# A change to a kernel

A Trainium2 kernel in raw Bass. Each change is traced through the code before it is run; then its result is given, and at the end why.

## The inputs

From the reference program:

~~~python
kernel_name = 'mk_adaln_attn_ffn_d2_seqx_r4_0f3c48'
~~~

The reference program's inputs, by name, type and shape:

~~~text
x: float32 [4, 512, 512]
fside_BxSxS_0: float32 [4, 512, 512]
cond_512: float32 [4, 128]
L0_cond_w: float32 [512]
L0_cond_u: float32 [512]
L0_attn_Wq: float32 [512, 512]
L0_attn_Wk: float32 [512, 512]
L0_attn_Wv: float32 [512, 512]
L0_attn_Wo: float32 [512, 512]
L0_attn_bo: float32 [512]
L0_cond2_w: float32 [512]
L0_cond2_u: float32 [512]
L0_ffn_rg_w: float32 [16, 512]
L0_ffn_ru_w: float32 [16, 512]
L0_ffn_extra_scale: float32 [16]
L0_ffn_extra_bias: float32 [16]
L0_ffn_Wg: float32 [16, 352, 512]
L0_ffn_Wu: float32 [16, 352, 512]
L0_ffn_Wd: float32 [16, 512, 352]
L0_ffn_Sg: float32 [704, 512]
L0_ffn_Su: float32 [704, 512]
L0_ffn_Sd: float32 [512, 704]
L1_cond_w: float32 [512]
L1_cond_u: float32 [512]
L1_attn_conv_w: float32 [512, 1, 4]
L1_attn_conv_b: float32 [512]
L1_attn_xproj_w: float32 [160, 512]
L1_attn_dtproj_w: float32 [512, 128]
L1_attn_dtproj_b: float32 [512]
L1_attn_A_log: float32 [512, 16]
L1_attn_D_skip: float32 [512]
L1_cond2_w: float32 [512]
L1_cond2_u: float32 [512]
L1_ffn_conv_w: float32 [512, 2]
L1_ffn_Wq: float32 [512, 256]
L1_ffn_Wk: float32 [512, 256]
L1_ffn_Wv: float32 [512, 512]
L1_ffn_Wg: float32 [512, 512]
L1_ffn_router_w: float32 [16, 32, 2]
L1_ffn_Wout: float32 [512, 512]
~~~

## The kernel

This version passes the check below. Parts that the changes do not touch are left out, as marked.

~~~python
from contextlib import ExitStack
import concourse.bass as bass
from concourse import mybir
F32 = mybir.dt.float32
I32 = mybir.dt.int32
U32 = mybir.dt.uint32
BF16 = mybir.dt.bfloat16
ALU = mybir.AluOpType
ACT = mybir.ActivationFunctionType
AX = mybir.AxisListType
ZERO = 1
P = 128
NB = 4
T = 512
C = 512
NC = C // P
NT = T // P
NK = NB * NC
NLAYER = 4
HEADS = 16
# ... lines 21 to 25 left out
EPS = 1e-5
# ... lines 27 to 33 left out
WBUF = 3
# ... lines 35 to 41 left out
        self.eng, self.sem, self.base, self.n = eng, sem, 0, 0
# ... lines 43 to 46 left out
    def sync(self):
        self.eng.wait_ge(self.sem, ZERO + self.base + self.n)
# ... lines 49 to 55 left out
def build(nc, io):
    ctx = ExitStack()
    with ctx:
        fresh = []
        def sem(name, stack=None):
            fresh.append((stack or ctx).enter_context(nc.semaphore(name)))
            return fresh[-1]
# ... lines 63 to 67 left out
                def _(sp):
                    for s in fresh:
                        sp.sem_inc(s, ZERO)
            fresh.clear()
        def sb(name, shape, dt=F32, stack=None):
            return (stack or ctx).enter_context(nc.sbuf_tensor(name, shape, dt))
# ... lines 74 to 78 left out
                def _(sp):
                    for s in held:
                        sp.sem_clear(s)
            stack.close()
        X = sb("X", [P, NK * T])
# ... lines 84 to 92 left out
        G_dram = nc.dram_tensor("G_scratch", [NLAYER * NK, P, T], F32, kind="Internal").ap()
# ... lines 94 to 125 left out
        def wkv_vector(dve, m, s, lk, own, euv_here=False, direct=False):
# ... lines 127 to 217 left out
                def _(pool):
                    pool.memset(ones[:], 1.0).then_inc(c_pool, 1)
                    pool.memset(ident[:], 0.0).then_inc(c_pool, 1)
                    pool.wait_ge(c_pool, ZERO + 2)
                    pool.affine_select(out=ident[:], in_=ident[:], compare_op=ALU.not_equal, fill=1.0, base=0,
                                       pattern=[[-1, P]], channel_multiplier=1).then_inc(c_pool, 1)
                    with pool.Fori(0, FIRST // 2) as i:
                        for s in range(2):
                            wkv_gpsimd(pool, i, s)
                @block.tensor
                def _(pe):
                    pe.wait_ge(c_pool, ZERO + 1)
                    pe.wait_ge(c_in, ZERO + 48)
                    pe.matmul(psum[0][:, 0:NB], ones[:], condT[:], start=True, stop=True).then_inc(c_pe, 1)
                @block.scalar
                def _(act):
                    act.wait_ge(c_pe, ZERO + 1)
                    act.activation(tf[:], psum[0][:, 0:NB], ACT.Sigmoid).then_inc(c_act, 1)
                    act.activation(ew[:], wst[:], ACT.Exp).then_inc(c_act, 1)
                    act.wait_ge(c_act, ZERO + 2)
                    act.activation(dcy[:], ew[:], ACT.Exp, scale=-1.0).then_inc(c_act, 1)
                    with act.Fori(0, FIRST // 2) as i:
                        for s in range(2):
                            wkv_scalar(act, i, s)
# ... lines 242 to 277 left out
        attention(nc, io, {**locals(), "sem": stage_sem, "pair": lambda n: [stage_sem(n + "0"), stage_sem(n + "1")]})
# ... lines 279 to 282 left out
def attention(nc, io, g):
    sb, sem, pair, X, ident, psum, G_dram = (g[k] for k in ("sb", "sem", "pair", "X", "ident", "psum", "G_dram"))
    wk_own, banks = g["wk_own"], g["banks"]
    ps_s, ps_t, ps_p, ps_c = psum[0:4], psum[4:6], psum[6], psum[7]
# ... lines 287 to 290 left out
    BUNCH = [[(0, 1, 2, 3)], [(0, 1), (2, 3)], [(0,), (1,), (2,), (3,)], [(0,), (1,), (2,), (3,)]]
# ... lines 292 to 303 left out
    def projected(x):
        b, s = x // ROW, x % ROW
        kind, row, part = [("q", b, 1), ("k", b, 1), ("o", b - 1, 0), ("o", b - 1, 1), ("o", b - 1, 2), ("o", b - 1, 3),
# ... lines 307 to 320 left out
    with ExitStack() as st:
        g["wkv_buffers"](st, "a")
        zeros = sb("zeros", [P, C], stack=st)
        wq, wk, wv, wo = (sb(f"at_w{n}", [P, NC, C], stack=st) for n in "qkvo")
# ... lines 325 to 337 left out
        rb = sb("rb", [P, T], stack=st)
# ... lines 339 to 363 left out
        with nc.Block() as block:
# ... lines 365 to 399 left out
            def _(pool):
                pool.memset(mask[:], 0.0).then_inc(a_mask, 1)
                pool.memset(zeros[:], 0.0).then_inc(a_mask, 1)
                pool.wait_ge(a_mask, ZERO + 2)
                pool.affine_select(out=mask[:], in_=mask[:], compare_op=ALU.is_ge, fill=MASKED, base=0,
                                   pattern=[[-1, P]], channel_multiplier=1).then_inc(a_mask, 1)
                for j in range(TILES):
                    g["wkv_gpsimd"](pool, *tile_at(j)[:2])
            @block.tensor
            def _(pe):
                def product(kind, b, part, out):
                    rc = r[b % 2]
# ... lines 412 to 417 left out
                def project(x):
                    kind, b, part = projected(x)
                    n = use_no[kind, b, part]
                    if n:
                        pe.wait_ge(a_pf, ZERO + n)
                    else:
                        pe.wait_ge(a_hf, ZERO + 1)
                    if kind == "o":
                        if b == 0 and part == 0:
                            pe.wait_ge(a_w[3], ZERO + 16)
                        pe.wait_ge(a_cn, ZERO + b * NHG + NHG)
                    else:
                        pe.wait_ge(a_r, ZERO + b + 1)
                    product(kind, b, part, ps_p[:]).then_inc(a_pr, 1)
# ... lines 432 to 472 left out
                def context(x):
                    grp, qt = x // NT, x % NT
                    b, hg = grp // NHG, grp % NHG
                    last = len(BUNCH[qt]) - 1
# ... lines 477 to 520 left out
            def _(act):
# ... lines 522 to 524 left out
                def evict(x):
                    kind, b, part = projected(x)
                    if kind == "o":
                        return
                    act.wait_ge(a_pr, ZERO + use_no[kind, b, part] + 1)
                    grp = b * NHG + part
                    if kind == "q":
                        act.activation(qT[grp % 2][:], ps_p[:], ACT.Copy, scale=float(DH) ** -0.5).then_inc(a_pf, 1)
                    elif kind == "k":
                        act.activation(kT[grp % 2][:], ps_p[:], ACT.Copy).then_inc(a_pf, 1)
                    else:
                        act.wait_ge(a_pv, ZERO + (b - 1) * ROW)
                        act.activation(v[b % 2][:, part, :], ps_p[:], ACT.Copy).then_inc(a_pf, 1)
# ... lines 538 to 549 left out
                def sigmoid(b):
                    if b >= 2:
                        act.wait_ge(a_pr, ZERO + use_no["k", b - 2, NHG - 1] + 1)
                    act.activation(r[b % 2][:].rearrange("p c t -> p (c t)"), X[:, b * NC * T:(b + 1) * NC * T],
                                   ACT.Sigmoid).then_inc(a_sig, 1)
# ... lines 555 to 565 left out
                def turned(x):
                    for i, heads in enumerate(BUNCH[x % NT]):
                        q, w = turn_no[x, i], slot_no[x, i]
                        if w >= RING:
                            act.wait_ge(a_pv, ZERO + slot_step[w - RING] + 1)
                        act.wait_ge(a_t, ZERO + q + 1)
                        n = len(heads) * (x % NT + 1) * P
                        act.activation(probT[w % RING][:, 0:n], ps_t[q % 2][:, 0:n], ACT.Copy).then_inc(a_te, 1)
# ... lines 574 to 599 left out
            def _(dve):
                own = Steps(dve, wk_own)
                own.n = FIRST * g["WKV_OWN"]
                def gated(b):
                    dve.wait_ge(a_g, ZERO + b * 16 + 16)
                    dve.wait_ge(a_sig, ZERO + b + 1)
                    rc = r[b % 2][:].rearrange("p c t -> p (c t)")
# ... lines 607 to 642 left out
                def add(b, m, bank):
                    xk = X[:, (b * NC + m) * T:(b * NC + m + 1) * T]
                    return dve.scalar_tensor_tensor(xk, bank, bo[:, m:m + 1], xk, ALU.add, ALU.add)
# ... lines 646 to 681 left out
def experts(nc, io, g):
    sb, sem, pair, X, ident, psum, G_dram = (g[k] for k in ("sb", "sem", "pair", "X", "ident", "psum", "G_dram"))
# ... lines 684 to 686 left out
    with ExitStack() as keep:
# ... lines 688 to 713 left out
        with ExitStack() as st:
# ... lines 715 to 726 left out
            before = sb("before", [P, P], stack=st)
# ... lines 728 to 743 left out
            with nc.Block() as block:
                @block.sync
                def _(sp):
# ... lines 747 to 758 left out
                    sp.dma_start(ebias[:], io["ebias"].to_broadcast([P, E])).then_inc(m_in, 16)
                    sp.dma_start(escale[:], io["escale"].to_broadcast([P, E])).then_inc(m_in, 16)
# ... lines 761 to 850 left out
                def _(act):
                    for b in range(NB):
                        if b >= 2:
                            act.wait_ge(m_r, ZERO + b - 1)
                        act.activation(sig[b % 2][:], X[:, b * NC * T:(b + 1) * NC * T], ACT.Sigmoid).then_inc(m_sig, 1)
                    def shared(b, copies):
                        for j, (_, n) in enumerate(SJ):
                            p, m = j % 2, b * (NSJ // 2) + j // 2
                            act.wait_ge(s_gu[p], ZERO + m + 1)
                            act.activation(ssl[p][0:n, :], ps_g[p][0:n, :], ACT.Silu).then_inc(s_sl[p], 1)
                            if copies:
                                act.activation(suu[p][0:n, :], ps_u[p][0:n, :], ACT.Copy).then_inc(s_sl[p], 1)
                    shared(0, True)
                    for t in range(TT):
                        p = t % 2
                        act.wait_ge(m_t[p], ZERO + t // 2 + 1)
                        act.activation(rtok[:, t, :], ps_t[p][:], ACT.Copy).then_inc(m_te[p], 1)
# ... lines 868 to 876 left out
                def _(dve):
# ... lines 878 to 903 left out
                    dve.tensor_tensor(S["s"], S["t0"], over_e(rt1["m"]), ALU.subtract).then_inc(m_d, 1)
# ... lines 905 to 970 left out
        GW, DW = NC * I, len(IJ) * C
        with ExitStack() as st:
            g["wkv_buffers"](st, "b")
            wg = sb("wg", [P, WBUF * GW], stack=st)
# ... lines 975 to 986 left out
            with nc.Block() as block:
                @block.sync
                def _(sp):
                    def load(n, m, q):
                        sp.wait_ge(b_tx[q % 2], ZERO + m)
                        sp.dma_start(xg[q][:], Xe[bass.ds(n * P, P)]).then_inc(b_x[q], 16)
# ... lines 993 to 1020 left out
                    for p in range(2):
                        sp.wait_ge(b_st[p], ZERO + 16 * NBLK // 2)
                        sp.wait_ge(g["wk_store"][p], ZERO + 16 * 2 * NK)
                @block.gpsimd
                def _(pool):
                    def load(e, s, first=False):
# ... lines 1027 to 1048 left out
                def _(pe):
# ... lines 1050 to 1056 left out
                    def gate(n, m, p, par):
# ... lines 1058 to 1107 left out
                def _(act):
# ... lines 1109 to 1112 left out
                    def evict_y(n, m, p):
                        act.wait_ge(b_y, ZERO + n + 1)
                        act.wait_ge(b_st[p], ZERO + m * 16)
                        act.activation(ys[p][:], ps_y[:], ACT.Copy).then_inc(b_ye, 1)
                    def body(i, tiles, first=False, last=False):
                        for q in range(UN):
                            n, m, p = i * UN + q, i * 2 + q // 2, q % 2
                            act.wait_ge(b_gate[p], ZERO + m + 1)
                            act.activation(sl[p][:], ps_g[p][:, 0:I], ACT.Silu).then_inc(b_sl[p], 1)
# ... lines 1122 to 1171 left out
def state_space(nc, io, g):
    sb, sem, pair, X, ident, psum, G_dram = (g[k] for k in ("sb", "sem", "pair", "X", "ident", "psum", "G_dram"))
    C_dram = nc.dram_tensor("C_scratch", [NS, T], F32, kind="Internal").ap()
    RING = 4
    TAPS = 4
# ... lines 1177 to 1198 left out
    SCALED = 2
    quarter = [slice(q * 32, q * 32 + 32) for q in range(P // 32)]
    v_in, v_c, v_sig, v_r, v_wf, v_cst, v_du, v_dl, v_a, v_dg = (
        sem(n) for n in ("v_in", "v_c", "v_sig", "v_r", "v_wf", "v_cst", "v_du", "v_dl", "v_a", "v_dg"))
# ... lines 1203 to 1212 left out
    with ExitStack() as st:
# ... lines 1214 to 1229 left out
        taps = sb("v_taps", [P, NC, TAPS], stack=st)
# ... lines 1231 to 1241 left out
        with nc.Block() as block:
            @block.sync
            def _(sp):
                sp.dma_start(taps[:], io["taps"]).then_inc(v_in, 16)
                sp.dma_start(cvec[:], io["cvec"]).then_inc(v_in, 16)
                sp.dma_start(xw[:], io["xprojT"].rearrange("(c p) n -> p c n", p=P)).then_inc(v_in, 16)
                sp.dma_start(dw[:], io["dtprojT"]).then_inc(v_in, 16)
                sp.dma_start(alog[:], io["alog"]).then_inc(v_in, 16)
# ... lines 1250 to 1267 left out
            def _(pool):
# ... lines 1269 to 1281 left out
                halves = [slice(0, NC // 2), slice(NC // 2, NC)]
                def delta_of(b):
                    pool.wait_ge(v_wf, ZERO + use_no["dl", b, NC - 1] + 1)
                    pool.wait_ge(v_ln, ZERO + b + 1)
                    for part in halves:
                        ins = pool.tensor_tensor(delta[b % 2][:, part, :], relu[:, part, :], delta[b % 2][:, part, :], ALU.add)
                    ins.then_inc(v_dl, 1)
                def product(b):
                    pool.wait_ge(v_dl, ZERO + b + 1)
                    for part in halves:
                        ins = pool.tensor_tensor(du[:, part, :], delta[b % 2][:, part, :], u[b][:, part, :], ALU.mult)
                    ins.then_inc(v_du, 1)
# ... lines 1294 to 1298 left out
                for m in range(ALL):
# ... lines 1300 to 1303 left out
                    for half in range(2):
                        two = slice(half * 2, half * 2 + 2)
                        pool.wait_ge(v_h, ZERO + m * NC + half * 2 + 2)
# ... lines 1307 to 1316 left out
            def _(pe):
# ... lines 1318 to 1332 left out
                def convolve(b, c):
                    pe.wait_ge(v_r, ZERO + b + 1)
                    for j in range(TAPS):
                        for r in range(NC):
                            mm = pe.matmul(ps_w[quarter[r], :], diag[quarter[c], r, j, :],
                                           R[quarter[c], b * NC + r, j:j + T], start=j == 0, stop=j == TAPS - 1)
                    return mm
                def project_dt(b):
                    pe.wait_ge(v_wf, ZERO + use_no["cv", b, NC - 1] + 1)
# ... lines 1342 to 1439 left out
            def _(act):
                def sigmoid(b):
                    act.wait_ge(d_x, ZERO + (b + 1) * NT)
                    if b:
                        act.wait_ge(v_r, ZERO + b)
                    act.activation(sig[:].rearrange("p c t -> p (c t)"), X[:, b * NC * T:(b + 1) * NC * T], ACT.Sigmoid
                                   ).then_inc(v_sig, 1)
# ... lines 1447 to 1450 left out
                def softplus(b, c):
# ... lines 1452 to 1455 left out
                    act.activation(d, ps_w[:], ACT.Abs, bias=cvec[:, 1, c:c + 1]).then_inc(v_soft, 1)
                    act.activation(relu[:, c, :], ps_w[:], ACT.Relu, bias=cvec[:, 1, c:c + 1]).then_inc(v_wf, 1)
                    act.wait_ge(v_soft, ZERO + i * 2 + 1)
                    act.activation(d, d, ACT.Exp, scale=-1.0).then_inc(v_soft, 1)
                def logarithm(b):
                    act.wait_ge(v_soft, ZERO + (b + 1) * NC * 2)
                    act.activation(delta[b % 2][:], delta[b % 2][:], ACT.Ln, bias=1.0).then_inc(v_ln, 1)
# ... lines 1463 to 1488 left out
                def row(b):
                    act.wait_ge(v_wf, ZERO + use_no["du", b, NT - 1] + 1)
                    for n in range(NS):
# ... lines 1492 to 1494 left out
                        for tt in range(SCALED):
                            act.activation(scaled[m % 2][:, tt, :], duT[b % 2][:, tt, :], ACT.Copy,
                                           scale=bT[b % 2][:, tt, n:n + 1])
                        for tt in range(SCALED, NT):
                            ins = act.activation(bd[m % 2][:, tt - SCALED, :], ident[:], ACT.Copy,
                                                 scale=bT[b % 2][:, tt, n:n + 1])
                        ins.then_inc(v_bd, 1)
# ... lines 1502 to 1512 left out
                        if m == 2:
                            sigmoid(NB - 1)
                            act.wait_ge(v_sig, ZERO + NB)
                            act.activation(sig[:], sig[:], ACT.Copy, scale=g["tfs"][:, NB - 1:NB]).then_inc(v_sig, 1)
# ... lines 1517 to 1519 left out
                act.activation(A[:], aexp[:], ACT.Copy, scale=-1.0).then_inc(v_a, 1)
                act.wait_ge(v_a, ZERO + 2)
                sigmoid(0)
                for t in range(TT):
                    for use in FRONT.get(t, []):
                        take(*use)
                    if t == 7:
                        sigmoid(1)
                    elif t == 11:
                        sigmoid(2)
                for b in range(NB):
                    row(b)
            @block.vector
            def _(dve):
                def row_of(b, c):
                    return X[:, (b * NC + c) * T:(b * NC + c + 1) * T]
                def add(t):
                    p, b = t % NT, t // NT
                    at = X[:].rearrange("p (k t) -> p k t", k=NK)[:, b * NC:b * NC + NC, p * P:p * P + P]
                    dve.wait_ge(d_done[p], ZERO + b + 1)
                    dve.tensor_tensor(at, at, ps_y[p][:].rearrange("p (c t) -> p c t", c=NC), ALU.add).then_inc(d_x, 1)
# ... lines 1541 to 1591 left out
                for c in range(NC):
                    for j in range(TAPS):
                        dve.tensor_scalar(diag[:, c, j, :], eye[:], taps[:, c, j:j + 1], None, ALU.mult
# ... lines 1595 to 1597 left out
                for t in range(TT):
# ... lines 1599 to 1605 left out
                    elif t == 9:
                        gated(1)
                    elif t == 12:
                        delta_of(0)
                        product(0)
                    elif t == 13:
                        gated(2)
                for b in range(NB):
                    row(b)
                take(NB - 1)
def linear_attention(nc, io, g):
    sb, sem, pair, X, ident, psum, G_dram = (g[k] for k in ("sb", "sem", "pair", "X", "ident", "psum", "G_dram"))
# ... lines 1618 to 1627 stand in the diff
    with ExitStack() as st:
# ... lines 1629 to 1641 stand in the diff
        oT = sb("f_oT", [P, NC, L * P], stack=st)
# ... lines 1643 to 1671 stand in the diff
                    if t + 2 < JT:
                        load(t + 2)
                    sp.wait_ge(f_out, ZERO + t * NC + NC)
# ... lines 1675 to 1698 stand in the diff
                            mm = pe.transpose(ps_t[l % 2][:, c * P:c * P + P], o[:, l, c * P:c * P + P], ident[:])
                        mm.then_inc(f_t[l % 2], 1)
                    for p in range(2):
                        pe.wait_ge(f_te[p], ZERO + t * 2 + 2)
                    for m in range(NC):
                        if t or m >= 2:
                            pe.wait_ge(f_out, ZERO + t * NC + m - 1)
                        for c in range(NC):
# ... lines 1707 to 1718 stand in the diff
                    if t:
                        act.wait_ge(f_cv, ZERO + t * 2 * NC)
                    act.activation(r[:], X[:].rearrange("p (k t) -> p k t", k=NK)[:, :, t * P:t * P + P], ACT.Sigmoid
# ... lines 1722 to 1763 stand in the diff
                    for l in range(L):
# ... lines 1765 to 1779 stand in the diff
                    own.sync()
                def convolve(t):
                    dve.wait_ge(f_g, ZERO + t * 16 + 16)
                    dve.wait_ge(f_sig, ZERO + t + 1)
# ... lines 1784 to 1792 stand in the diff
                    dve.wait_ge(f_cv, ZERO + t * 2 * NC + NC)
                    for c in range(NC):
                        dve.scalar_tensor_tensor(cv[:, NC + c::NC, :], r[:, c:NK - NC:NC, :], taps[:, c, 0:1],
                                                 cv[:, NC + c::NC, :], ALU.mult, ALU.add).then_inc(f_cv, 1)
                def add(t, m):
                    dve.wait_ge(f_w[m % 2], ZERO + t * 2 + m // 2 + 1)
                    if m == 0 and t:
                        dve.wait_ge(f_st, ZERO + t * 16)
# ... lines 1801 to 1881 stand in the diff
    hk = C // 2 // HEADS
    inv = (1.0 / 10000.0 ** (np.arange(0, hk, 2, dtype=np.float32) / hk)).astype(np.float32)
    a = np.arange(NB, dtype=np.float32)[:, None] * inv[None, :]
    return np.stack([np.cos(a), np.sin(a)]).astype(np.float32).reshape(1, -1)
def prepare(inputs):
    import numpy as np
    n = {k: np.asarray(v) for k, v in inputs.items()}
    def tiles(a):
        return np.ascontiguousarray(a.reshape(NB, T, NC, P).transpose(0, 2, 3, 1).reshape(NK, P, T))
    def columns(a):
        return np.ascontiguousarray(a.reshape(-1, P).T)
    inner = np.arange(C).reshape(NC, NC, 32).transpose(1, 0, 2).reshape(C)
    names = ["L0_cond", "L0_cond2", "L1_cond", "L1_cond2"]
    return {
# ... lines 1896 to 1907 left out
        "taps": np.ascontiguousarray(n["L1_attn_conv_w"].reshape(NC, P, 4).transpose(1, 0, 2)),
        "cvec": columns(np.stack([n["L1_attn_conv_b"], n["L1_attn_dtproj_b"], n["L1_attn_D_skip"]])[:, inner]).reshape(P, 3, NC),
        "alog": np.ascontiguousarray(n["L1_attn_A_log"][inner].reshape(NC, P, NS).transpose(1, 0, 2)),
        "Wqk": np.ascontiguousarray(np.concatenate([n["L1_ffn_Wq"], n["L1_ffn_Wk"]], 1)),
        "fWv": n["L1_ffn_Wv"], "fWg": n["L1_ffn_Wg"], "fWout": n["L1_ffn_Wout"],
        "ftaps": np.ascontiguousarray(n["L1_ffn_conv_w"].reshape(NC, P, 2).transpose(1, 0, 2)),
        "fr": np.ascontiguousarray(n["L1_ffn_router_w"].reshape(C, 2).T).reshape(1, 2 * C),
        "cs": rotary(),
# ... lines 1916 to 1919 left out
def kernel(**inputs):
# ... lines 1921 to 1925 left out
    io = {k: nc.dram_tensor("in_" + k, a.shape, mybir.dt.from_np(a.dtype), kind="ExternalInput").ap()
          for k, a in arrays.items()}
    io["out"] = nc.dram_tensor("out", (NK, P, T), F32, kind="ExternalOutput").ap()
    build(nc, io)
    got = run(nc, [{"in_" + k: a for k, a in arrays.items()}], core_ids=[0]).results[0]["out"]
    return np.ascontiguousarray(got.reshape(NB, NC, P, T).transpose(0, 3, 1, 2).reshape(NB, T, C))
~~~

## The check

Each version is built for the chip and then run in the instruction-level simulator with its race detector on. The run must end, and the outputs must be finite and agree with the reference within bounds. A version can fail by a data race, a semaphore race, a deadlock, NaN or inf, wrong values, a read of memory that it has not written, or a refusal by the build. The simulator fills memory that was never written with NaN and refuses most reads of bytes that still belong to an earlier tile. The race detector takes semaphore waits and drains, with what follows from them, as order. Queue order serves between TensorE's matmuls and transposes, except in the row-tile case below; on another engine it does not order a compute instruction's write after an earlier compute instruction's read, whatever the distance. It also counts as data races, when nothing orders them, two engines on one PSUM bank and 32-partition quadrant, reads included; two matmuls from different row tiles of one tiling mode into one bank and quadrant; and two Pool instructions in which different Q7 cores both read or both write the same 16 partitions, the cores being counted from each operand's start partition. A wait on an engine's compute instruction covers its earlier compute instructions. Most reads of SBUF or PSUM bytes last written under another tensor's name are refused, padding included.

## Change 1, to the kernel above

~~~diff
--- before.py
+++ after.py
@@ -1618,10 +1618,13 @@
     L = NB
     DK = C // 2
     HK, HV = DK // HEADS, C // HEADS
+    JT = T // P
+    USES = ["d"] + ["v"] * L + ["k"] * L + ["g"] * L
+    ROUTER, VALUES, KEYS, GATES, END = 0, 1, 1 + L, 1 + 2 * L, 1 + 3 * L
     f_in, f_g, f_sig, f_r, f_cv, f_xs, f_own, f_o, f_std, f_sc, f_d, f_st, f_var, f_out = (
         sem(n) for n in ("f_in", "f_g", "f_sig", "f_r", "f_cv", "f_xs", "f_own", "f_o", "f_std", "f_sc", "f_d",
                          "f_st", "f_var", "f_out"))
-    f_p, f_pf = ([sem(f"{n}{j}") for j in range(4)] for n in ("f_p", "f_pf"))
+    f_p, f_pf, f_w2 = (sem(n) for n in ("f_p", "f_pf", "f_w2"))
     f_wt = [sem(f"f_wt{j}") for j in range(4)]
     f_t, f_te, f_w = (pair(n) for n in ("f_t", "f_te", "f_w"))
     g["start"]()
@@ -1629,13 +1632,10 @@
         wqk, wv, wg, wo = (sb(f"f_w{n}", [P, NC, C], stack=st) for n in ("qk", "v", "g", "o"))
         gt = sb("f_gt", [P, NK, P], stack=st)
         r = sb("f_rt", [P, NK, P], stack=st)
-        cv = sb("f_conv", [P, NK, P], stack=st)
-        xs = sb("f_xst", [P, NK, P], stack=st)
-        qk = [sb(f"f_qk{j}", [P, L, 2 * DK], stack=st) for j in range(2)]
-        v = [sb(f"f_v{j}", [P, L, C], stack=st) for j in range(2)]
+        xs = [sb(f"f_xst{j}", [P, NK, P], stack=st) for j in range(2)]
+        qk = [sb(f"f_qk{j}", [P, L, 2 * DK], stack=st) for j in range(3)]
+        v = [sb(f"f_v{j}", [P, L, C], stack=st) for j in range(3)]
         gate = [sb(f"f_gate{j}", [P, L, C], stack=st) for j in range(2)]
-        ra = sb("f_ra", [P, L, 2 * HEADS, HK // 2], stack=st)
-        rb = sb("f_rb", [P, L, 2 * HEADS, HK // 2], stack=st)
         rot = sb("f_rot", [P, L, 2 * HEADS, HK], stack=st)
         vw = sb("f_vw", [P, L, C], stack=st)
         o = sb("f_ot", [P, L, C], stack=st)
@@ -1643,29 +1643,33 @@
         xo = sb("f_xo", [P, NK, P], stack=st)
         cs = sb("f_cs", [P, 2, L, HK // 2], stack=st)
         taps = sb("f_taps", [P, NC, 2], stack=st)
-        rr = sb("f_rr", [P, 2, C], stack=st)
-        rd = sb("f_rd", [P, C], stack=st)
+        w2 = sb("f_w2t", [P, NC, HEADS], stack=st)
         eps = sb("f_eps", [P, 1], stack=st)
+        dd = [sb(f"f_dd{j}", [P, L * HEADS], stack=st) for j in range(3)]
         tiny = {n: sb(f"f_{n}", [P, L * HEADS], stack=st) for n in
-                ("dd", "ad", "sel", "sc_", "cnt", "rc", "fl", "mu", "var_", "std_", "rs")}
-        same = sb("f_same", [P, L, L, HEADS], stack=st)
+                ("ad", "sel", "sc_", "cnt", "rc", "fl", "mu", "var_", "std_", "rs")}
+        earlier = sb("f_earlier", [P, L, L, HEADS], stack=st)
         dots = sb("f_dots", [P, L, L, HEADS], stack=st)
         ps_p, ps_t, ps_w = psum[0:4], psum[4:6], psum[6:8]
-        JT = T // P
+        rr = o[:, 0:2, :]
+        rd = oT[:, 0, :]
+        halves = vw[:].rearrange("p l c -> p (l c)")
+        ra, rb = (halves[:, j * L * DK:(j + 1) * L * DK].rearrange("p (l h d) -> p l h d", l=L, d=HK // 2) for j in range(2))
+        same = vw[:, L - 1, DK:].rearrange("p (l m h) -> p l m h", l=L, m=L)
         with nc.Block() as block:
             @block.sync
             def _(sp):
-                sp.dma_start(taps[:], io["ftaps"]).then_inc(f_in, 16)
-                sp.dma_start(cs[:].rearrange("p a l d -> p (a l d)"), io["cs"].to_broadcast([P, 2 * L * HK // 2])
-                             ).then_inc(f_in, 16)
-                sp.dma_start(rr[:].rearrange("p a c -> p (a c)"), io["fr"].to_broadcast([P, 2 * C])).then_inc(f_in, 16)
                 def load(t):
                     if t:
                         sp.wait_ge(f_r, ZERO + t * L)
                     sp.dma_start(gt[:], G_dram[3 * NK:4 * NK].rearrange("k p t -> p k t")[:, :, t * P:t * P + P]
                                  ).then_inc(f_g, 16)
                 load(0)
-                for i, (w, n) in enumerate(((wqk, "Wqk"), (wv, "fWv"), (wg, "fWg"), (wo, "fWout"))):
+                sp.dma_start(taps[:], io["ftaps"]).then_inc(f_in, 16)
+                sp.dma_start(cs[:].rearrange("p a l d -> p (a l d)"), io["cs"].to_broadcast([P, 2 * L * HK // 2])
+                             ).then_inc(f_in, 16)
+                sp.dma_start(rr.rearrange("p a c -> p (a c)"), io["fr"].to_broadcast([P, 2 * C])).then_inc(f_in, 16)
+                for i, (w, n) in enumerate(((wv, "fWv"), (wqk, "Wqk"), (wg, "fWg"), (wo, "fWout"))):
                     sp.dma_start(w[:], io[n].rearrange("(c p) n -> p c n", p=P)).then_inc(f_wt[i], 16)
                 load(1)
                 for t in range(JT):
@@ -1675,24 +1679,44 @@
                     sp.dma_start(io["out"].rearrange("k p t -> p k t")[:, :, t * P:t * P + P], xo[:]
                                  ).then_inc(f_st, 16)
                 sp.wait_ge(f_st, ZERO + 16 * JT)
+            @block.gpsimd
+            def _(pool):
+                pool.memset(dots[:], 0.0).then_inc(f_w2, 1)
+                pool.memset(earlier[:], 1.0).then_inc(f_w2, 1)
+                for l in range(L - 1):
+                    if l == 0:
+                        pool.wait_ge(f_w2, ZERO + 2)
+                    pool.memset(earlier[:, l, l + 1:, :], 0.0).then_inc(f_w2, 1)
             @block.tensor
             def _(pe):
-                def project(t):
-                    pe.wait_ge(f_xs, ZERO + t + 1)
+                def project(t, first, stop):
+                    if first == 0:
+                        pe.wait_ge(f_xs, ZERO + t + 1)
+                    x = xs[t % 2]
+                    for use in range(first, stop):
+                        i = t * END + use
+                        if t == 0 and use in (ROUTER, VALUES, KEYS, GATES):
+                            if use == ROUTER:
+                                pe.wait_ge(f_w2, ZERO + L + 2)
+                            else:
+                                pe.wait_ge(f_wt[use // L], ZERO + 16)
+                        if i >= 4:
+                            pe.wait_ge(f_pf, ZERO + i - 3)
+                        ps = ps_p[i % 4]
+                        if USES[use] == "d":
+                            for l in range(L):
+                                for c in range(NC):
+                                    mm = pe.matmul(ps[:, l * HEADS:(l + 1) * HEADS], x[:, l * NC + c, :], w2[:, c, :],
+                                                   start=c == 0, stop=c == NC - 1)
+                        else:
+                            w, l = {"v": wv, "k": wqk, "g": wg}[USES[use]], (use - 1) % L
+                            for c in range(NC):
+                                mm = pe.matmul(ps[:], x[:, l * NC + c, :], w[:, c, :], start=c == 0, stop=c == NC - 1)
+                        mm.then_inc(f_p, 1)
+                def output(t):
                     for l in range(L):
-                        for j, w in enumerate((wqk, wv, wg)):
-                            use = l * 3 + j
-                            if not (t or l):
-                                pe.wait_ge(f_wt[j], ZERO + 16)
-                            if t or use >= 4:
-                                pe.wait_ge(f_pf[use % 4], ZERO + t * 3 + use // 4)
-                            for c in range(NC):
-                                mm = pe.matmul(ps_p[use % 4][:], xs[:, l * NC + c, :], w[:, c, :],
-                                               start=c == 0, stop=c == NC - 1)
-                            mm.then_inc(f_p[use % 4], 1)
-                def output(t):
-                    pe.wait_ge(f_o, ZERO + t + 1)
-                    for l in range(L):
+                        if l % 2 == 0:
+                            pe.wait_ge(f_o, ZERO + t * 2 + l // 2 + 1)
                         if t or l >= 2:
                             pe.wait_ge(f_te[l % 2], ZERO + t * 2 + l // 2)
                         for c in range(NC):
@@ -1707,12 +1731,15 @@
                             mm = pe.matmul(ps_w[m % 2][:], wo[:, c, m * P:m * P + P], oT[:, c, :],
                                            start=c == 0, stop=c == NC - 1)
                         mm.then_inc(f_w[m % 2], 1)
-                project(0)
+                project(0, ROUTER, END)
+                project(1, ROUTER, END)
                 pe.wait_ge(f_wt[3], ZERO + 16)
-                for t in range(JT):
-                    if t + 1 < JT:
-                        project(t + 1)
-                    output(t)
+                for t in range(2, JT):
+                    project(t, ROUTER, GATES)
+                    output(t - 2)
+                    project(t, GATES, END)
+                output(JT - 2)
+                output(JT - 1)
             @block.scalar
             def _(act):
                 def sigmoid(t):
@@ -1722,42 +1749,38 @@
                                    ).then_inc(f_sig, 1)
                 def silu(t):
                     act.wait_ge(f_cv, ZERO + (t + 1) * 2 * NC)
-                    act.activation(xs[:], cv[:], ACT.Silu).then_inc(f_xs, 1)
-                def evict(t, use):
-                    l, j = use // 3, use % 3
-                    act.wait_ge(f_p[use % 4], ZERO + t * 3 + use // 4 + 1)
-                    if use == 0 and t >= 2:
-                        act.wait_ge(f_o, ZERO + t - 1)
-                    ps = ps_p[use % 4]
-                    if j == 0:
-                        act.activation(qk[t % 2][:, l, 0:DK], ps[:, 0:DK], ACT.Silu)
-                        ins = act.activation(qk[t % 2][:, l, DK:], ps[:, DK:], ACT.Copy)
-                    elif j == 1:
-                        ins = act.activation(v[t % 2][:, l, :], ps[:], ACT.Copy)
-                    else:
-                        ins = act.activation(gate[t % 2][:, l, :], ps[:], ACT.Silu)
-                    ins.then_inc(f_pf[use % 4], 1)
-                sigmoid(0)
-                silu(0)
-                sigmoid(1)
-                for use in range(3 * L):
-                    evict(0, use)
-                silu(1)
-                for t in range(JT):
-                    for use in range(3 * L):
-                        if t + 1 < JT:
-                            evict(t + 1, use)
-                        if use == 3 and t + 2 < JT:
-                            sigmoid(t + 2)
-                        if use == 5:
-                            act.wait_ge(f_d, ZERO + t * 2 + 1)
-                            act.activation(tiny["sc_"][:], tiny["ad"][:], ACT.Sigmoid).then_inc(f_sc, 1)
-                        if use == 8:
-                            act.wait_ge(f_d, ZERO + t * 2 + 2)
-                            act.activation(vw[:], o[:], ACT.Square).then_inc(f_sc, 1)
-                            act.wait_ge(f_var, ZERO + t + 1)
-                            act.activation(tiny["std_"][:], tiny["var_"][:], ACT.Sqrt, bias=eps[:], scale=1.0 / HV
-                                           ).then_inc(f_std, 1)
+                    act.activation(xs[t % 2][:], xs[t % 2][:], ACT.Silu).then_inc(f_xs, 1)
+                def evict(t, first, stop):
+                    for use in range(first, stop):
+                        i = t * END + use
+                        act.wait_ge(f_p, ZERO + i + 1)
+                        if use == ROUTER and t >= 3:
+                            act.wait_ge(f_o, ZERO + (t - 2) * 2)
+                        if use == GATES and t >= 2:
+                            act.wait_ge(f_o, ZERO + (t - 1) * 2)
+                        ps, l = ps_p[i % 4], (use - 1) % L
+                        if USES[use] == "d":
+                            ins = act.activation(dd[t % 3][:], ps[:, 0:L * HEADS], ACT.Copy)
+                        elif USES[use] == "k":
+                            act.activation(qk[t % 3][:, l, 0:DK], ps[:, 0:DK], ACT.Silu)
+                            ins = act.activation(qk[t % 3][:, l, DK:], ps[:, DK:], ACT.Copy)
+                        elif USES[use] == "v":
+                            ins = act.activation(v[t % 3][:, l, :], ps[:], ACT.Copy)
+                        else:
+                            ins = act.activation(gate[t % 2][:, l, :], ps[:], ACT.Silu)
+                        ins.then_inc(f_pf, 1)
+                def score(t):
+                    act.wait_ge(f_d, ZERO + t * 3 + 1)
+                    act.activation(tiny["sc_"][:], tiny["ad"][:], ACT.Sigmoid).then_inc(f_sc, 1)
+                def squares(t):
+                    for half in range(2):
+                        act.wait_ge(f_d, ZERO + t * 3 + half + 2)
+                        two = slice(half * 2, half * 2 + 2)
+                        act.activation(vw[:, two, :], o[:, two, :], ACT.Square).then_inc(f_sc, 1)
+                    act.wait_ge(f_var, ZERO + t + 1)
+                    act.activation(tiny["std_"][:], tiny["var_"][:], ACT.Sqrt, bias=eps[:], scale=1.0 / HV
+                                   ).then_inc(f_std, 1)
+                def turned(t):
                     if t:
                         for p in range(2):
                             act.wait_ge(f_w[p], ZERO + t * 2)
@@ -1765,15 +1788,40 @@
                         act.wait_ge(f_t[l % 2], ZERO + t * 2 + l // 2 + 1)
                         act.activation(oT[:, :, l * P:l * P + P], ps_t[l % 2][:].rearrange("p (c t) -> p c t", c=NC),
                                        ACT.Copy).then_inc(f_te[l % 2], 1)
-                    if t + 2 < JT:
-                        silu(t + 2)
+                sigmoid(0)
+                silu(0)
+                sigmoid(1)
+                evict(0, ROUTER, VALUES)
+                silu(1)
+                evict(0, VALUES, GATES)
+                score(0)
+                evict(0, GATES, END)
+                sigmoid(2)
+                evict(1, ROUTER, KEYS)
+                silu(2)
+                evict(1, KEYS, KEYS + 2)
+                squares(0)
+                evict(1, KEYS + 2, END)
+                score(1)
+                evict(2, ROUTER, KEYS)
+                sigmoid(3)
+                evict(2, KEYS, GATES)
+                turned(0)
+                silu(3)
+                squares(1)
+                evict(2, GATES, END)
+                score(2)
+                evict(3, ROUTER, GATES)
+                turned(1)
+                squares(2)
+                evict(3, GATES, END)
+                score(3)
+                turned(2)
+                squares(3)
+                turned(3)
             @block.vector
             def _(dve):
                 own = Steps(dve, f_own)
-                dve.wait_ge(f_in, ZERO + 48)
-                own(dve.memset(eps[:], EPS))
-                own(dve.tensor_tensor(rd[:], rr[:, 1, :], rr[:, 0, :], ALU.subtract))
-                own.sync()
                 K = {k: x[:] for k, x in tiny.items()}
                 def do(ins):
                     own(ins)
@@ -1784,9 +1832,12 @@
                     for l in range(L):
                         x, y = r[:, l * NC:(l + 1) * NC, :], gt[:, l * NC:(l + 1) * NC, :]
                         dve.scalar_tensor_tensor(x, x, g["tfs"][:, l:l + 1], y, ALU.mult, ALU.mult).then_inc(f_r, 1)
-                    if t:
-                        dve.wait_ge(f_xs, ZERO + t)
+                    if t >= 2:
+                        dve.wait_ge(f_p, ZERO + (t - 1) * END)
+                    if t == 0:
+                        dve.wait_ge(f_in, ZERO + 48)
                     dve.wait_ge(f_r, ZERO + t * L + L)
+                    cv = xs[t % 2]
                     for c in range(NC):
                         dve.tensor_scalar(cv[:, c::NC, :], r[:, c::NC, :], taps[:, c, 1:2], None, ALU.mult
                                           ).then_inc(f_cv, 1)
@@ -1801,81 +1852,119 @@
                     dve.tensor_tensor(xo[:, m::NC, :],
                                       X[:].rearrange("p (k t) -> p k t", k=NK)[:, m::NC, t * P:t * P + P],
                                       ps_w[m % 2][:].rearrange("p (l t) -> p l t", l=L), ALU.add).then_inc(f_out, 1)
+                def router():
+                    dve.wait_ge(f_in, ZERO + 48)
+                    own(dve.memset(eps[:], EPS))
+                    do(dve.tensor_tensor(rd, rr[:, 1, :], rr[:, 0, :], ALU.subtract))
+                    dve.wait_ge(f_wt[0], ZERO + 16)
+                    do(dve.tensor_tensor(vw[:], wv[:], rd.rearrange("p (o c) -> p o c", o=1).to_broadcast([P, NC, C]),
+                                         ALU.mult))
+                    dve.wait_ge(f_w2, ZERO + L + 1)
+                    dve.tensor_reduce(w2[:].rearrange("p c h -> p (c h)"),
+                                      vw[:].rearrange("p c (h d) -> p (c h) d", d=HV), AX.X, ALU.add).then_inc(f_w2, 1)
                 def attend(t):
-                    V, QK = v[t % 2], qk[t % 2]
-                    for j in range(4):
-                        dve.wait_ge(f_pf[j], ZERO + t * 3 + 3)
-                    do(dve.tensor_tensor(vw[:], V[:], rd[:].rearrange("p (o c) -> p o c", o=1).to_broadcast([P, L, C]),
-                                         ALU.mult))
-                    do(dve.tensor_reduce(K["dd"], vw[:].rearrange("p l (h d) -> p (l h) d", d=HV), AX.X, ALU.add))
-                    own(dve.tensor_scalar(K["sel"], K["dd"], 0.0, None, ALU.is_gt))
-                    dve.scalar_tensor_tensor(K["ad"], K["dd"], -1.0, K["dd"], ALU.mult, ALU.max).then_inc(f_d, 1)
-                    if t:
-                        add(t - 1, 1)
+                    V, QK = v[t % 3], qk[t % 3]
+                    last = t == JT - 1
+                    dve.wait_ge(f_pf, ZERO + t * END + VALUES)
+                    own(dve.tensor_scalar(K["sel"], dd[t % 3][:], 0.0, None, ALU.is_gt))
+                    dve.scalar_tensor_tensor(K["ad"], dd[t % 3][:], -1.0, dd[t % 3][:], ALU.mult, ALU.max).then_inc(f_d, 1)
+                    own.sync()
+                    dve.wait_ge(f_pf, ZERO + t * END + GATES)
                     q4 = QK[:].rearrange("p l (h d) -> p l h d", d=HK)
                     x1, x2 = q4[:, :, :, 0:HK // 2], q4[:, :, :, HK // 2:]
                     cos, sin = (cs[:, a].rearrange("p l (o d) -> p l o d", o=1).to_broadcast([P, L, 2 * HEADS, HK // 2])
                                 for a in range(2))
-                    own(dve.tensor_tensor(ra[:], x1, cos, ALU.mult))
-                    do(dve.tensor_tensor(rb[:], x2, sin, ALU.mult))
-                    do(dve.tensor_tensor(rot[:, :, :, 0:HK // 2], ra[:], rb[:], ALU.subtract))
-                    if t:
-                        add(t - 1, 2)
-                    own(dve.tensor_tensor(ra[:], x2, cos, ALU.mult))
-                    do(dve.tensor_tensor(rb[:], x1, sin, ALU.mult))
-                    do(dve.tensor_tensor(rot[:, :, :, HK // 2:], ra[:], rb[:], ALU.add))
-                    if t:
-                        add(t - 1, 3)
+                    own(dve.tensor_tensor(ra, x1, cos, ALU.mult))
+                    do(dve.tensor_tensor(rb, x2, sin, ALU.mult))
+                    do(dve.tensor_tensor(rot[:, :, :, 0:HK // 2], ra, rb, ALU.subtract))
+                    own(dve.tensor_tensor(ra, x2, cos, ALU.mult))
+                    do(dve.tensor_tensor(rb, x1, sin, ALU.mult))
+                    do(dve.tensor_tensor(rot[:, :, :, HK // 2:], ra, rb, ALU.add))
                     sel = K["sel"].rearrange("p (l h) -> p l h", l=L)
+                    do(dve.tensor_tensor(same, K["sel"].rearrange("p (o l h) -> p o l h", o=1, l=L)
+                                         .to_broadcast([P, L, L, HEADS]),
+                                         K["sel"].rearrange("p (l o h) -> p l o h", l=L, o=1)
+                                         .to_broadcast([P, L, L, HEADS]), ALU.is_equal))
+                    do(dve.tensor_tensor(same, same, earlier[:], ALU.mult))
+                    do(dve.tensor_reduce(K["cnt"], same.rearrange("p l m h -> p l h m"), AX.X, ALU.add))
+                    own(dve.reciprocal(K["rc"], K["cnt"]))
+                    if t >= 2:
+                        add(t - 2, 2)
+                        add(t - 2, 3)
                     for l in range(L):
                         n = l + 1
                         ql = rot[:, l:l + 1, 0:HEADS, :].rearrange("p o h d -> p o (h d)").to_broadcast([P, n, DK])
                         km = rot[:, 0:n, HEADS:, :].rearrange("p m h d -> p m (h d)")
-                        own(dve.tensor_tensor(same[:, l, 0:n, :], sel[:, 0:n, :],
-                                              sel[:, l:l + 1, :].to_broadcast([P, n, HEADS]), ALU.is_equal))
                         do(dve.tensor_tensor(vw[:, 0:n, 0:DK], km, ql, ALU.mult))
-                        own(dve.tensor_reduce(K["cnt"].rearrange("p (l h) -> p l h", l=L)[:, l, :],
-                                              same[:, l, 0:n, :].rearrange("p m h -> p h m"), AX.X, ALU.add))
                         do(dve.tensor_reduce(dots[:, l, 0:n, :], vw[:, 0:n, 0:DK].rearrange("p m (h d) -> p m h d", d=HK),
                                              AX.X, ALU.add))
-                        own(dve.tensor_tensor(dots[:, l, 0:n, :], dots[:, l, 0:n, :], same[:, l, 0:n, :], ALU.mult))
-                    do(dve.reciprocal(K["rc"], K["cnt"]))
-                    dve.wait_ge(f_sc, ZERO + t * 2 + 1)
+                    do(dve.tensor_tensor(dots[:], dots[:], same, ALU.mult))
+                    dve.wait_ge(f_sc, ZERO + t * 3 + 1)
                     do(dve.scalar_tensor_tensor(K["fl"], K["sc_"], float(HK) ** -0.5, K["rc"], ALU.mult, ALU.mult))
-                    fl = K["fl"].rearrange("p (l h) -> p l h", l=L)
+                    do(dve.tensor_tensor(dots[:], dots[:], K["fl"].rearrange("p (l o h) -> p l o h", l=L, o=1)
+                                         .to_broadcast([P, L, L, HEADS]), ALU.mult))
+                    if t + 2 < JT:
+                        convolve(t + 2)
                     if t:
                         for p in range(2):
                             dve.wait_ge(f_t[p], ZERO + t * 2)
-                    for l in range(L):
-                        n = l + 1
-                        do(dve.tensor_tensor(dots[:, l, 0:n, :], dots[:, l, 0:n, :],
-                                             fl[:, l:l + 1, :].to_broadcast([P, n, HEADS]), ALU.mult))
-                        do(dve.tensor_tensor(vw[:, 0:n, :].rearrange("p m (h d) -> p m h d", d=HV),
-                                             V[:, 0:n, :].rearrange("p m (h d) -> p m h d", d=HV),
-                                             dots[:, l, 0:n, :].rearrange("p m (h o) -> p m h o", o=1)
-                                             .to_broadcast([P, n, HEADS, HV]), ALU.mult))
-                        do(dve.tensor_reduce(o[:, l, :], vw[:, 0:n, :].rearrange("p m c -> p c m"), AX.X, ALU.add))
-                    o3 = o[:].rearrange("p l (h d) -> p (l h) d", d=HV)
-                    def wide(a):
-                        return a.rearrange("p (n o) -> p n o", o=1).to_broadcast([P, L * HEADS, HV])
-                    do(dve.tensor_reduce(K["mu"], o3, AX.X, ALU.add))
+                    def weighed(out, l, m):
+                        n = m.stop - m.start
+                        return dve.tensor_tensor(out.rearrange("p m (h d) -> p m h d", d=HV),
+                                                 V[:, m, :].rearrange("p m (h d) -> p m h d", d=HV),
+                                                 dots[:, l, m, :].rearrange("p m (h o) -> p m h o", o=1)
+                                                 .to_broadcast([P, n, HEADS, HV]), ALU.mult)
+                    own(weighed(o[:, 0:1, :], 0, slice(0, 1)))
+                    do(weighed(vw[:, 0:2, :], 1, slice(0, 2)))
+                    do(dve.tensor_tensor(o[:, 1, :], vw[:, 0, :], vw[:, 1, :], ALU.add))
+                    do(weighed(vw[:, 0:3, :], 2, slice(0, 3)))
+                    do(dve.tensor_tensor(vw[:, 0, :], vw[:, 0, :], vw[:, 1, :], ALU.add))
+                    do(dve.tensor_tensor(o[:, 2, :], vw[:, 0, :], vw[:, 2, :], ALU.add))
+                    do(weighed(vw[:], 3, slice(0, 4)))
+                    do(dve.tensor_tensor(vw[:, 0:2, :], vw[:, 0:2, :], vw[:, 2:4, :], ALU.add))
+                    do(dve.tensor_tensor(o[:, 3, :], vw[:, 0, :], vw[:, 1, :], ALU.add))
+                    if last:
+                        add(t - 1, 0)
+                    def wide(a, half):
+                        n = L * HEADS // 2
+                        return a[:, half * n:(half + 1) * n].rearrange("p (n o) -> p n o", o=1).to_broadcast([P, n, HV])
+                    def part(a, half):
+                        return a[:, half * 2:half * 2 + 2, :].rearrange("p l (h d) -> p (l h) d", d=HV)
+                    some = [slice(half * L * HEADS // 2, (half + 1) * L * HEADS // 2) for half in range(2)]
+                    for half in range(2):
+                        own(dve.tensor_reduce(K["mu"][:, some[half]], part(o, half), AX.X, ALU.add))
+                    own.sync()
                     do(dve.tensor_scalar(K["mu"], K["mu"], 1.0 / HV, None, ALU.mult))
-                    dve.tensor_tensor(o3, o3, wide(K["mu"]), ALU.subtract).then_inc(f_d, 1)
-                    dve.wait_ge(f_sc, ZERO + t * 2 + 2)
-                    dve.tensor_reduce(K["var_"], vw[:].rearrange("p l (h d) -> p (l h) d", d=HV), AX.X, ALU.add
-                                      ).then_inc(f_var, 1)
+                    for half in range(2):
+                        dve.tensor_tensor(part(o, half), part(o, half), wide(K["mu"], half), ALU.subtract).then_inc(f_d, 1)
+                    if last:
+                        add(t - 1, 1)
+                    for half in range(2):
+                        dve.wait_ge(f_sc, ZERO + t * 3 + half + 2)
+                        ins = dve.tensor_reduce(K["var_"][:, some[half]], part(vw, half), AX.X, ALU.add)
+                        if half:
+                            ins.then_inc(f_var, 1)
+                        else:
+                            own(ins)
+                    if last:
+                        add(t - 1, 2)
+                    dve.wait_ge(f_pf, ZERO + (t + 1) * END)
+                    do(dve.tensor_tensor(o[:], o[:], gate[t % 2][:], ALU.mult))
+                    if last:
+                        add(t - 1, 3)
                     dve.wait_ge(f_std, ZERO + t + 1)
                     do(dve.reciprocal(K["rs"], K["std_"]))
-                    do(dve.tensor_tensor(o3, o3, wide(K["rs"]), ALU.mult))
-                    dve.tensor_tensor(o[:], o[:], gate[t % 2][:], ALU.mult).then_inc(f_o, 1)
+                    for half in range(2):
+                        dve.tensor_tensor(part(o, half), part(o, half), wide(K["rs"], half), ALU.mult).then_inc(f_o, 1)
+                    if t and not last:
+                        add(t - 1, 0)
+                        add(t - 1, 1)
                 convolve(0)
+                router()
                 convolve(1)
                 for t in range(JT):
                     attend(t)
-                    if t + 2 < JT:
-                        convolve(t + 2)
-                    add(t, 0)
-                for m in range(1, NC):
+                for m in range(NC):
                     add(JT - 1, m)
 def rotary():
     import numpy as np
~~~

### Trace

1. Hunks in order.
 - Constants: `JT=4`, `USES` of 13 entries, `END=13`, `ROUTER..GATES = 0,1,5,9`. `f_p`, `f_pf` and `f_w2` become single semaphores.
 - Buffers: `cv` is gone and `xs` has two copies; `qk`, `v` and `dd` have three. `rr` aliases `o[:,0:2]`, `rd` aliases `oT[:,0,:]`, and `ra`, `rb`, `same` alias `vw`.
 - Sync: `load(0)` goes first; the weight order becomes wv, wqk, wg, wo.
 - Pool: memsets `dots` and `earlier`, on `f_w2`.
 - Tensor: `project(t, first, stop)` over four banks; `output` waits `f_o` per half.
 - Scalar: a hand-written order of evict, score, squares, turned.
 - Vector: `router`, a rewritten `attend`, moved `add` and `convolve`.

2. Space. Removed, beside `same`, whose 1 KiB `earlier` takes over: cv 8 KiB, ra and rb (each L*2*HEADS*HK/2 = 4*32*8*4 = 4 KiB), rr 4, rd 2 KiB, so 22 KiB. Added, beside `earlier`: one xs (16*128*4 = 8 KiB), one qk 8, one v 8, w2 256 B and two dd of 256 B, so about 24.8 KiB. Net growth is near 2.75 KiB, and the full total cannot be formed from the printed lines.

3. Alias shapes. HK = 256/16 = 16, HV = 32. `halves` is 2048 wide; ra is columns 0:1024 and rb 1024:2048, each 4*32*8 = 1024. `same` is `vw[:, 3, 256:512]` = 256 = 4*4*16. Does `same` collide with rb? It is written after `do` on the final rot add, so rb is dead. Later the dots loop writes `vw[:, 0:n, 0:DK]`, and row 3 columns 0:256 stay clear of `same`. `weighed(vw[:],3)` overwrites `same` after the `dots*same` product. This closes.

4. Pool and f_w2. dots is increment 1, earlier 2, then three more at l=0..2, giving 5 = L+1. The vector wait `ZERO + L + 1` is all five, and its own reduce makes 6; PE waits L+2 = 6. Can the Pool wait `ZERO+2` be met by other increments? Only the two memsets precede it. The remaining three slices are disjoint (`[:, l, l+1:]`). The vector increment follows its wait for 5. dots unwritten upper parts are zero, so 0*0 is finite.

5. router. w2[c,h] = sum over d of Wv[p,c,(h d)]*rd. `vw` is [P,4,512]; wv is [P,NC,C], both matching. The reduce follows `do`, whose sync covers vw. dd = x·w2 is the same quantity as before, reassociated. Is the sign test (`sel`) sensitive? Rounding moves near-ties only; the reference's own sum order differs as well.
 Is `oT` written by `turned(0)` after rd's last read? turned(0) waits f_t, which follows f_o, later vector work. `rr` in `o` is read by the subtract, synced, and o's first write is vector later. Does `vw` in attend(0) race with the w2 reduce's read? The reduce increments f_w2, not own. attend(0) writes ra after `f_pf >= GATES`: f_pf follows f_p, which follows PE's wait on f_w2 6. The order is transitive.

6. convolve and xs. cv = xs[t%2]; at t=0 f_in is waited. Three f_in DMAs give 48, full. At t>=2 the wait is `f_p >= (t-1)*END`: for t=2, 13 = all of project(0), the reader of xs[0]. The silu write of xs[0] precedes. r: sigmoid(t) waits f_cv t*8. The gt load waits f_r t*4. The in-place Silu by silu reads xs after f_cv (t+1)*8. Good. convolve(1) writes xs[1] fresh.

7. PE. i = t*13+use, bank i%4, and `i>=4` waits f_pf i-3, the eviction of use i-4. PE at t=0: VALUES waits f_wt[1//4=0], KEYS f_wt[5//4=1], GATES f_wt[9//4=2]. These match wv, wqk, wg. The router product in one bank: 16 groups, 4 column slices of 16, `start` each. Groups are sequential, each finished before the next, and start clears bits, not data; columns are disjoint. All 4 slices stay valid.
 Index check: `(use-1)%L`: 1→0, 5→0, 9→0. Right.

8. Scalar evict guards. ROUTER t=3 waits f_o (1)*2 = 2: attend(0) finished; it guards dd[0], v[0], qk[0]. GATES t>=2 waits f_o (t-1)*2: t=2 → 2, meaning attend(0)'s gate[0] read is done; t=3 → 4. f_o is two increments per t, after the gate product with sync. v[t%3] for t=3 reuses v[0]. Closed.

9. Deadlock run. Vector: convolve(0), router, convolve(1), attend(0). Scalar: sigmoid(0), silu(0), sigmoid(1), evict(0,0), silu(1), evict values and keys (uses 1..8), score(0) waiting f_d 1. Vector attend(0) waits f_pf 1, raises f_d. Score passes.
 Then evict gates 9..12, sigmoid(2) which waits f_cv 16 and, unless gt is loaded... only f_cv. Vector meanwhile needs f_pf 9, f_sc 1, then convolve(2): f_g 48 needs load(2), printed as `load(t+2)` in sync's loop at t=0 after load(1); load waits f_r 8; fine. It needs f_sig 3 (sigmoid(2) follows evict 0 only) and f_p 13.
 Scalar evict(1, 0..4), silu(2) waits f_cv 24. Vector then subtracts mu, f_d 2 and 3. Scalar evict(1,5..6), squares(0), f_var. Vector before the gate product waits f_pf 13: met. The f_std wait is met by squares(0). f_o reaches 2.

10. t=1. Scalar: evict(1,7..12), score(1) on f_d 4. Vector attend(1) needs f_pf 14 and 22: evict(1,7..8) come before score. f_d 4 rises. evict(2,0..4) needs PE project(2, 0..8) on f_xs 3: given by silu(2). sigmoid(3) waits f_cv 24, met. evict(2,5..8), then turned(0) waits f_t: PE output(0) after project(2,0..8), f_o 2. Vector at attend(1): convolve(3) needs f_sig 4 and f_p 26: project(1) done. It then waits f_t 2 per parity: output(0) transposes waiting f_te: l=2 waits f_te[0] 1, from turned(0). turned(0) ran before silu(3). PE output then waits f_te 2, and for m: `t or m>=2` waits f_out 1 at m=2, so adds (0,0) must happen. Vector issues add(0,0), add(0,1) only at the end of attend(1), requiring f_sc from squares(1) and f_pf 26. Scalar: turned(0), silu(3) (f_cv 32 from convolve(3)), squares(1). None needs PE. f_o 4, then add(0,0), add(0,1) free PE m=2,3. Then `project(2, GATES)` and evict(2, GATES), which waits f_o 2. No cycle.

11. t=2. attend(2) waits f_pf 27 and 35 (evict(2,0..8), done). add(0,2), add(0,3) need f_w from output(0) m=2,3, whose f_out waits are met. score(2) is after evict(2,9..12), which needs PE gates after output(0): m=3 waits f_out 2. Fine. f_sc count 7 then. Vector waits f_t 4 (output(1)): scalar evict(3,0..8) waits f_o 2, PE project(3) needs xs silu(3). turned(1) waits f_w 2 each: output(0) complete. output(1) m=0 waits f_out 4-1=3: add(0,2); met. squares(2), then vector f_pf 39: evict(2) done. add(1,0), add(1,1) end it.

12. t=3. add(1,2..3) before dots; `f_st` wait at m=0 only. attend(3) needs f_pf 40, 48: evict(3,0..8) precede turned(1). score(3) comes after evict(3,GATES), which waits f_o 4 and PE gates after output(1), needing add(1,0),(1,1): end of attend(2). Good. The vector's f_t 6 wait needs output(2) transposes on f_o 6 and f_te by turned(2), which precedes squares(3). turned(2) waits f_w 4: output(1) m=2,3, freed. Then add(2,0) in attend(3), add(2,1), squares(3), add(2,2): f_w needs f_out 8+1, 10; met in order. f_pf 52 is done. turned(3) last; output(3) runs through the final adds. f_sc counts: score(t) = 3t+1. Order score(0), squares(0), score(1)... holds monotone.

13. Races on vw. squares(t) half 0 writes vw rows 0,1 while the vector is past its vw reads (all `do`). f_d half waits cover it. var_ reads after f_sc. attend(t+1) writes ra into vw: var_ half 0 is own, half 1 f_var; f_std (awaited) implies f_var. Closed. squares reads o while `o*gate` writes: the f_sc 3t+3 wait precedes. K["mu"] reads by half subtracts: next write to mu comes after f_sc, which waits those. `rs` and `part(o)` f_o increments; the next `K["rs"]` write comes after f_sc/f_t waits on PE past f_o. `o` at t+1 is written after f_t of t. K["ad"] is rewritten at t+1 after f_sc t. K["sel"] reads closed by `do`. `sc_` written by score(t+1) on f_d, after the fl sync. `own(reciprocal(rc))` then the next `do` syncs cumulatively. dots by `weighed` o row 0 own, synced later.

14. o row writes versus halves. The `weighed(o[:,0:1],0)` product and others are disjoint. In-place `vw[:,0]` adds have identical output and input. `vw[:,0:2] += vw[:,2:4]` has aligned in-place first input. Legal, with start partitions all 0 and operands in SBUF. Patterns: `[P,4,16 over o,...]` 4-D ones such as q4 with stride and cos broadcast are those of the old code. `same` broadcast product: out [p,l,m,h], with sel over `o l h` and `l o h`, is 4-D. The causal mask: earlier[l, m>l] = 0. cnt reduces over m via `p l m h -> p l h m`, giving [P,4,16]-shaped reduce output into K["cnt"], which is flat [P,64]. The earlier code rearranged its output to `p (l h) -> p l h` sliced to [P,16], matching its reduced input. Here the output has shape [P,64] and the reduction of a [P,4,16,4] input gives [P,4,16].

15. Does the builder refuse that? The old code elsewhere: `tensor_reduce(K["dd"], vw "p (l h) d")` merged dims to match; likewise dots' output is [P,n,16] for a 4-D input. Element counts agree (64). Counts, not shapes, matter to the engine, as writes are counted exactly and the stream order l,h is the same. Whether the builder demands equal shapes is not shown, so it remains an open doubt rather than a finding.

16. Race on DMA. rr into `o` and `load(0)` first are covered by f_in 48. The ps_p banks with f_p and f_pf waits cover each PE and ACT pair; `add` reads ps_w as before. PE's rewrite of ps_w waits f_out. xs write by convolve(2) versus silu(0)'s write: f_p implies f_xs. The eps memset precedes `squares` through f_var.

17. Weighing: no certain fault was followed through. The riskiest new access is xs[t%2] being rewritten by convolve(t+2) under PE reads, closed by `dve.wait_ge(f_p, ZERO + (t - 1) * END)`. The residual doubts are the shape of the cnt reduce and space growth. The forecast is a pass.

Verdict before the run: it passes the check (chance of passing: 72 in 100).

### Result

The version deadlocked.

~~~text
DeadlockException: Deadlock detected!
simulate(): machine quiescent with 45 timeline(s) still parked — deadlock:
  core 0 I-15807: parked on SemWait { wait: SyncWait { sync_type: semaphore, id: 251, ant_name: Some("f_out"), wait_mode: sem_ge_imm, wait_value: Some(5), wait_reg: None }, receive_overhead_ns: 0 }
  core 0 I-16073: parked on SemWait { wait: SyncWait { sync_type: semaphore, id: 251, ant_name: Some("f_out"), wait_mode: sem_ge_imm, wait_value: Some(2), wait_reg: None }, receive_overhead_ns: 29 }
  core 0 I-16428: parked on SemWait { wait: SyncWait { sync_type: semaphore, id: 242, ant_name: Some("f_cv"), wait_mode: sem_ge_imm, wait_value: Some(33), wait_reg: None }, receive_overhead_ns: 8 }
[cut]
~~~

## Trying a fix

With `ZERO = 1`, the parked waits are `f_out` for 4 increments (sync, its t=0 store), `f_out` for 1 (tensor, `output(0)` at m=2) and `f_cv` for 32 (scalar, `silu(3)`). The message is cut before any vector line, but the code closes the ring. The change put `convolve(3)` inside `attend(1)`, where it waits `f_g` 64 and so needs `load(3)`. Sync issues that load at t=1, behind the t=0 wait for all of `add(0, 0..3)`. Those adds follow `convolve(3)`: two end `attend(1)`, two stand in `attend(2)`. Step 10 lists `f_sig` and `f_p` for `convolve(3)` but omits `f_g`. To keep the new vector order, the repair must issue `load(3)` without waiting for tile 0's adds; hoisting the loads does so.

~~~diff
--- before.py
+++ after.py
@@ -1672,8 +1672,7 @@
                 for i, (w, n) in enumerate(((wv, "fWv"), (wqk, "Wqk"), (wg, "fWg"), (wo, "fWout"))):
                     sp.dma_start(w[:], io[n].rearrange("(c p) n -> p c n", p=P)).then_inc(f_wt[i], 16)
-                load(1)
+                for t in range(1, JT):
+                    load(t)
                 for t in range(JT):
-                    if t + 2 < JT:
-                        load(t + 2)
                     sp.wait_ge(f_out, ZERO + t * NC + NC)
                     sp.dma_start(io["out"].rearrange("k p t -> p k t")[:, :, t * P:t * P + P], xo[:]
~~~

`load(3)` now waits only `f_r` 12, raised by `convolve(2)` in `attend(0)`, which needs no store. That wait also protects `gt` and orders the next `f_g` increments after the 48 wait. Store 0 still comes in time for `add(1, 0)`, because `add(0, 3)` precedes it in `attend(2)`. No buffer or count grows. Recounting tiles 1 to 3 finds no other ring; a race or value fault beyond the old stop remains the main risk. Chance of passing: 84 in 100.

The patched version passed the check.

The pass confirms that `load(3)` behind sync's t=0 `f_out` wait closed the ring, and the check finds no second fault behind it. The patch cures the fault: `load(3)` keeps its `f_r` wait, so `gt` stays protected. Store 0 now stands behind that wait, which `convolve(2)` meets before `add(0, 0)`; the new vector order is kept whole. The patched version was not run on a chip.

## Why change 1 failed

One queue's waits hold back everything issued after them, so a load must not stand behind a wait that its own consumer meets later. Before the change, `add(0, 0)` ran ahead of `attend(1)` and `add(0, 1)` to `add(0, 3)` inside it, all before `convolve(3)`. Putting off those adds alone was enough. A chip would hang too: the Trainium skill's page on debugging hangs names unsatisfiable semaphore waits as a cause.

The trace in hindsight. Step 10 went wrong. It says "convolve(3) needs f_sig 4 and f_p 26" and leaves out `f_g`, the first wait in `convolve`. Step 9 had checked that wait for `convolve(2)` and closed it with `load(2)`, in "sync's loop at t=0"; nothing repeated the check for `load(3)`. Step 10 itself placed two adds "only at the end of attend(1)", and step 11 the other two in `attend(2)`, so half of the ring was in the trace. Step 10's "No cycle" is false. Its "None needs PE" holds only beyond the transposes of `output(0)`, which `turned(0)` awaits on `f_t`.

Two slips elsewhere did not decide the run. Step 7 counts "16 groups" for the router product: the code has four accumulation groups, one for each `l`, of four matmuls each, and the conclusion about the columns stands. Step 16 covers `load(0)` by `f_in` 48, but that load increments `f_g`, and `convolve(0)` waits for `f_g` 16; `f_in` counts `taps`, `cs` and `rr`.

Steps 11 and 12 trace states that the failing version never reaches, and step 17's forecast falls with step 10.

Step 15's doubt about the `cnt` reduce is settled for the check: the patched version has the same line and passed.

To carry over. When a change moves a consumer earlier or its completions later, walk the queue that issues its loads in issue order and check, for every trip, that no load the consumer awaits stands behind a wait that only work after that use of the load, on any engine, can satisfy.
